# A change to a kernel

A Trainium2 kernel in raw Bass. Each change is traced through the code before it is run; then its result is given, and at the end why.

## The inputs

From the reference program:

~~~python
kernel_name = 'mk_conv_preact_d2_conv_nchw256_49dd4a'
_drawn_inputs = setup_inputs
def setup_inputs(seed: int = 0):
    np.random.seed(seed)
    _w = jnp.asarray
    def _rec_inputs():
        import jax
        import jax.numpy as jnp
        _gk = jax.random.key(seed)
        x = -0.0002023 + 1 * jax.random.normal(jax.random.fold_in(_gk, 1), (8, 256, 56, 56), jnp.float32)
        return x
    x = _rec_inputs()
    def _L0_conv_setup():
        import jax, jax.numpy as jnp
        import numpy as np
        KH, KW = (3, 3)
        PAD = 1
        STRIDE = 1
        IN_CH, OUT_CH = (256, 256)
        SPARSITY = 0.9
        key = jax.random.key(seed)
        kx, kw, km = jax.random.split(key, 3)
        x = jax.random.normal(kx, (8, IN_CH, 56, 56), dtype=jnp.float32)
        in_feats = IN_CH * KH * KW
        w_dense = jax.random.normal(kw, (OUT_CH, in_feats), dtype=jnp.float32) * 0.05
        mask = (jax.random.uniform(km, (OUT_CH, in_feats)) > SPARSITY).astype(jnp.float32)
        weight = w_dense * mask
        return {'x': x, 'weight': weight}
    _L0_conv_all = _L0_conv_setup()
    _L0_conv_in = {k: v for k, v in _L0_conv_all.items() if k in ('weight', )}
    del _L0_conv_all
    def _L1_conv_setup():
        import jax, jax.numpy as jnp
        from jax import lax
        import numpy as np
        WS = 4
        DIM = 8
        HEADS = 32
        TOT = 256
        CIN = 256
        COUT = 256
        NS = 1
        BN_EPS = 1e-05
        def _avg_pool5(x):
            s = lax.reduce_window(x, 0.0, lax.add, (1, 1, 5, 5), (1, 1, 1, 1), [(0, 0), (0, 0), (2, 2), (2, 2)])
            return s / 25.0
        key = jax.random.key(seed)
        k0, k1, k2 = jax.random.split(key, 3)
        B, H, W = (4, 192, 192)
        x = jax.random.normal(k0, (B, CIN, H, W), jnp.float32)
        qkv_w = jax.random.normal(k1, (3 * TOT, CIN), jnp.float32) * 0.02
        proj_w = jax.random.normal(k2, (COUT, TOT * (1 + NS)), jnp.float32) * 0.02
        bn_gamma = jnp.ones((COUT,), jnp.float32)
        bn_beta = jnp.zeros((COUT,), jnp.float32)
        bn_mean = jnp.zeros((COUT,), jnp.float32)
        bn_var = jnp.ones((COUT,), jnp.float32)
        return {'x': x, 'qkv_w': qkv_w, 'proj_w': proj_w, 'bn_gamma': bn_gamma, 'bn_beta': bn_beta, 'bn_mean': bn_mean, 'bn_var': bn_var}
    _L1_conv_all = _L1_conv_setup()
    _L1_conv_in = {k: v for k, v in _L1_conv_all.items() if k in ('qkv_w', 'proj_w', 'bn_gamma', 'bn_beta', 'bn_mean', 'bn_var', )}
    del _L1_conv_all
    return {
        "x": x,
        "L0_conv_weight": _L0_conv_in["weight"],
        "L1_conv_qkv_w": _L1_conv_in["qkv_w"],
        "L1_conv_proj_w": _L1_conv_in["proj_w"],
        "L1_conv_bn_gamma": _L1_conv_in["bn_gamma"],
        "L1_conv_bn_beta": _L1_conv_in["bn_beta"],
        "L1_conv_bn_mean": _L1_conv_in["bn_mean"],
        "L1_conv_bn_var": _L1_conv_in["bn_var"],
    }
def setup_inputs(seed=0):
    import zlib
    import numpy as np
    out = dict(_drawn_inputs(seed))
    spreads = {'L1_conv_bn_gamma': (1.0, 0.6),
     'L1_conv_bn_beta': (0.0, 0.1),
     'L1_conv_bn_mean': (0.0, 0.1),
     'L1_conv_bn_var': (1.0, 0.6)}
    factors = {}
    for name, (base, spread) in spreads.items():
        noise = np.random.default_rng([zlib.crc32(name.encode()), seed]).standard_normal(out[name].shape)
        drawn = base * np.exp(spread * noise) if base else spread * noise
        out[name] = jnp.asarray(drawn.astype(out[name].dtype))
    for name, factor in factors.items():
        out[name] = (out[name] * factor).astype(out[name].dtype)
    return out
~~~

## The kernel

This version passes the check below. Parts that the changes do not touch are left out, as marked.

~~~python
import numpy as np
import concourse.bass as bass
from concourse import mybir
from contextlib import ExitStack
F32 = mybir.dt.float32
F32R = mybir.dt.float32r
ALU = mybir.AluOpType
ACT = mybir.ActivationFunctionType
B, C, H, W = 8, 256, 56, 56
P = 128
KT = C // P
MT = C // P
HW = H * W
TAPS = 3
PADW = W + 2
PRODUCTS = (1, 2, 0, 3)
PARTS = ((0, 0), (0, 1), (1, 0))
PAIRS = W // 2
CONV_H = 14
CONV_CHUNKS = H // CONV_H
CONV_IN = CONV_H + 2
CONV_N = CONV_H * PAIRS
CONV_D = KT * CONV_IN * PAIRS
CONV_STEPS = CONV_CHUNKS * len(PRODUCTS)
XP_STEPS = 2 * CONV_CHUNKS - 1
TAPS_K = KT * TAPS * C
WS = 4
TOK = WS * WS
WIN_PER_ROW = W // WS
ROWS = H // WS
ROW_TOK = WIN_PER_ROW * TOK
NWIN = WIN_PER_ROW // 2
TT = NWIN * TOK
TILES = 2 * ROWS
CHUNKS = TILES // 4
CHUNK = HW // CHUNKS
DIM = 8
G = 2 * C // P
HEADS_G = P // DIM
QUADS = P // 32
HEADS_Q = 32 // DIM
KVW = QUADS * HEADS_Q * (DIM + 1)
QW = HEADS_Q * (DIM + 1)
SLOTS = NWIN + 1
GN_GROUP = C // 32
GN_EPS = 1e-5
BN_EPS = 1e-5
DEN_EPS = 1e-15
POOL_SCALE = 1.0 / 25.0
BATCHES = ((0, 3), (3, 2), (5, 2))
T_A = 4
DMA = 16
CONSTS = 9
BANK_Q = 0
BANK_TA = 1
BANK_KV = 2
BANK_S = (3, 4)
BANK_O = (5, 6, 7)
BANK_TB = 7
BANK_C = ((5, 6), (3, 4))
PLACE = {"act": ((0, 0), (0, 1), (1, 0)), "pool": ((0, 2), (0, 3)), "dve": ((1, 1), (1, 2), (1, 3))}
def build(nc, x, w_conv, w_q, w_kv, w_proj, bn, gavg, pool_m, ident, hmask, vinit, out):
    ctx = ExitStack()
    with ctx:
        def sb(name, shape, dtype=F32):
            return ctx.enter_context(nc.sbuf_tensor(name, shape, dtype))
        def sem(name):
            return ctx.enter_context(nc.semaphore(name))
# ... lines 69 to 71 left out
        wp = sb("wp", [P, G, C])
        bnp = sb("bnp", [P, 4, MT])
        gav = sb("gav", [P, P])
# ... lines 75 to 77 left out
        xs = sb("xs", [P, 2, KT, HW])
        xp = sb("xp", [P, KT, CONV_IN, PADW])
        dp = sb("dp", [P, 2, 2, CONV_D], F32R)
        st0 = sb("st0", [P, KT, CHUNKS, 6])
        st1 = sb("st1", [P, KT, 2 * CONV_CHUNKS, 6])
        mv = sb("mv", [P, KT, 2])
        dev = sb("dev", [P, 8, KT])
        gn0 = sb("gn0", [P, 2, KT])
        gn1 = sb("gn1", [P, 2, KT])
        bni = sb("bni", [P, MT])
        bns = sb("bns", [P, MT])
# ... lines 89 to 103 left out
        at = sb("at", [P, G, 2, ROW_TOK])
        yb = sb("yb", [P, MT, ROW_TOK])
        ps = ctx.enter_context(nc.psum_tensor("ps", [P, 8, 512], F32))
# ... lines 107 to 110 left out
        wouter = xp[:].rearrange("p k y x -> p (k y x)")[:, 0:TAPS_K].rearrange("p (a o) -> p a o", o=C)
        wprod = (wraw[:, :, 0, :], wsum, wraw[:, :, 1, :], wraw[:, :, 2, :])
        x_loaded = sem("x_loaded")
        w_loaded = sem("w_loaded")
        c_loaded = sem("c_loaded")
        ve_loaded = sem("ve_loaded")
        stored = sem("stored")
# ... lines 118 to 125 left out
        proj_done = sem("proj_done")
# ... lines 127 to 129 left out
        placed = {e: sem("placed_" + e) for e in PLACE}
        q_ready = sem("q_ready")
        qraw_ready = sem("qraw_ready")
        at_ready = sem("at_ready")
        y_ready = sem("y_ready")
# ... lines 135 to 138 left out
        conv_added = sem("conv_added")
# ... lines 140 to 145 left out
        gn_step = sem("gn_step")
        gn_var = sem("gn_var")
        st0_done = sem("st0_done")
        st1_done = sem("st1_done")
# ... lines 150 to 160 left out
        out_ready = sem("out_ready")
        block = ctx.enter_context(nc.Block())
        N_ACT, N_POOL, N_DVE = (len(PLACE[e]) for e in ("act", "pool", "dve"))
        def slots(eng, b, slot, last):
            slot(b * TILES - 1, b * ROWS, -1, b, 0, last)
            for t in range(4):
                slot(b * TILES + t, b * ROWS, t, b, 0, last)
            with eng.Fori(1, CHUNKS - 1) as c:
                for t in range(4):
                    slot(b * TILES + c * 4 + t, b * ROWS + c * 2, 4 + t, b, c, last)
            for i in range(TILES - 4, TILES + 3):
                slot(b * TILES + i, b * ROWS + (i // 4) * 2, i, b, i // 4, last)
        def grow(R0, i, r):
            return R0 + (r - (2 * (i // 4) if i >= 0 else 0))
        def lrow(c, i, r):
            return c * 2 + (r - (2 * (i // 4) if i >= 0 else 0))
        def xs_row(par, mt, row, n=ROW_TOK):
            return xs[:, bass.ds(par, 1), mt, bass.ds(row * ROW_TOK, n)]
        def alone(eng, value):
            value = value if isinstance(value, int) else eng.to_reg(value)
            eng.wait_ge(c_loaded, DMA)
            return value
        @block.sync
        def _(sp):
            def load_x(img):
                for kt in range(KT):
                    sp.dma_start(xs[:, bass.ds(img % 2, 1), kt, :],
                                 x[bass.ds(img, 1), kt * P:(kt + 1) * P, :].rearrange("o p n -> p o n")).then_inc(x_loaded, DMA)
            sp.dma_start(wspace[:, 0:TAPS * TAPS_K], w_conv).then_inc(w_loaded, DMA)
            load_x(0)
            for dst, src in ((gav, gavg), (bnp, bn)):
                sp.dma_start(dst[:], src).then_inc(c_loaded, DMA)
            for dst, src in ((wq, w_q), (wkv, w_kv), (wp, w_proj), (poolm, pool_m), (idn, ident), (hm, hmask)):
                sp.dma_start(dst[:], src).then_inc(c_loaded, DMA)
            sp.dma_start(ve[:], vinit).then_inc(c_loaded, DMA)
            sp.wait_ge(c_loaded, CONSTS * DMA)
            sp.wait_ge(x_loaded, KT * DMA)
            sp.wait_ge(w_ready, len(PRODUCTS))
            load_x(1)
            def slot(T, R0, i, b, c, last):
                if i + 1 < TILES:
                    par = (i + 1) % 2
                    sp.wait_ge(vp_ready, alone(sp, T + 2))
                    if i >= 0:
                        sp.wait_ge(ktv_done, alone(sp, 2 * T + 2))
                    for w in range(NWIN):
                        sp.dma_start(ve[w * TOK:(w + 1) * TOK, w].rearrange("p h c -> p (h c)"),
                                     raw[w * TOK:(w + 1) * TOK, par, C:3 * C]).then_inc(ve_loaded, DMA)
                if i % 2 == 0 and 0 <= (i - 4) // 2 < ROWS:
                    r = (i - 4) // 2
                    sp.wait_ge(out_ready, alone(sp, grow(R0, i, r) + 1))
                    row = lrow(c, i, r)
                    for mt in range(MT):
                        sp.dma_start(out[bass.ds(b, 1), mt * P:(mt + 1) * P, bass.ds(row * ROW_TOK, ROW_TOK)]
                                     .rearrange("o p n -> p o n"),
                                     xs_row(b % 2, mt, row)).then_inc(stored, DMA)
            with sp.Fori(0, B - 2) as b:
                slots(sp, b, slot, False)
                sp.wait_ge(stored, alone(sp, (b + 1) * (MT * ROWS * DMA)))
                load_x(b + 2)
            with sp.Fori(B - 2, B) as b:
                slots(sp, b, slot, False)
            sp.wait_ge(stored, B * MT * ROWS * DMA)
        @block.tensor
        def _(pe):
            def conv(img):
                with pe.Fori(0, CONV_CHUNKS) as c:
                    for kk, k in enumerate(PRODUCTS):
                        v = (img * CONV_CHUNKS + c) * len(PRODUCTS) + kk
                        pe.wait_ge(d_low, v + 1)
                        for mt in range(MT):
                            pe.wait_ge(conv_added, 2 * v + mt + 1)
                            n = 0
                            for part_w, part_d in PARTS:
                                for kt in range(KT):
                                    for dy in range(TAPS):
                                        d0 = (kt * CONV_IN + dy) * PAIRS
                                        last = nc.tensor.matmul(
                                            ps[:, BANK_C[kk % 2][mt], 0:CONV_N],
                                            wc[:, part_w, k, kt * TAPS + dy, mt * P:(mt + 1) * P],
                                            dp[:, kk % 2, part_d, d0:d0 + CONV_N],
                                            start=(n == 0), stop=(n == len(PARTS) * KT * TAPS - 1))
                                        n += 1
                            last.then_inc(conv_done, 1)
            def group_sums(n):
                for s in range(2):
                    pe.wait_ge(gn_in, 2 * n + s + 1)
                    src = mv[:, :, 0] if s == 0 else dev[:, 1, :]
                    nc.tensor.matmul(ps[:, BANK_Q, s * KT:(s + 1) * KT], gav[:], src,
                                     start=True, stop=True).then_inc(gsum_done, 1)
            def slot(T, R0, i, b, c, last_image):
                par1, par = (i + 1) % 2, i % 2
# ... lines 253 to 280 left out
                                    ps[32 * g:32 * g + 32, BANK_O[n], (w - w0) * KVW:(w - w0 + 1) * KVW],
                                    qs[:, g, rp, o:o + 2 * TOK], kvb[:, g, w, :], start=True, stop=True)
                        last.then_inc(att_done, 1)
                if i + 1 < TILES:
                    pe.wait_ge(raw_ready, T + 2)
                    nc.tensor.matmul(ps[0:TT, BANK_KV, :], poolm[:], raw[:, par1, 0:2 * C],
                                     start=True, stop=True).then_inc(pool_done, 1)
                if 0 <= i < TILES:
                    for h in range(2):
# ... lines 290 to 311 left out
                if 1 <= i <= TILES:
                    for n, (w0, w1) in enumerate(((0, T_A), (T_A, NWIN))):
                        pe.wait_ge(ao_ready, 3 * T + (n - 1))
                        if n == 0 and i >= 2:
                            pe.wait_ge(at_ready, 2 * T - 3)
                        for w in range(w0, w1):
                            last = nc.tensor.transpose(ps[:, BANK_TA if n == 0 else BANK_TB, (w - w0) * P:(w - w0 + 1) * P],
                                                       ao[:, w, :], idn[:])
                        last.then_inc(tr_done, 1)
                if i % 2 == 0 and 0 <= (i - 4) // 2 < ROWS:
                    r = (i - 4) // 2
                    pe.wait_ge(at_ready, 2 * T - 4)
                    if i == TILES and not last_image:
                        pe.wait_ge(gn_var, 2 * b + 3)
                    if i < TILES:
                        pe.wait_ge(q_ready, grow(R0, i, i // 2) + 1)
                        pe.wait_ge(qraw_ready, grow(R0, i, i // 2) + 1)
                    else:
                        pe.wait_ge(y_ready, grow(R0, i, r))
                    for mt in range(MT):
                        for g in range(G):
                            last = nc.tensor.matmul(ps[:, BANK_Q, mt * ROW_TOK:(mt + 1) * ROW_TOK],
                                                    wp[:, g, mt * P:(mt + 1) * P], at[:, g, r % 2, :],
                                                    start=(g == 0), stop=(g == G - 1))
                    last.then_inc(proj_done, 1)
                if i == TILES - 1 and not last_image:
                    pe.wait_ge(y_ready, grow(R0, i, (i - 5) // 2) + 1)
                    group_sums(2 * b + 2)
            pe.wait_ge(c_loaded, CONSTS * DMA)
            group_sums(0)
            pe.wait_ge(w_ready, len(PRODUCTS))
            conv(0)
            group_sums(1)
            with pe.Fori(0, B - 1) as b:
                slots(pe, b, slot, False)
                conv(b + 1)
                pe.wait_ge(y_ready, (b + 1) * ROWS)
                pe.wait_ge(at_ready, (b + 1) * (2 * TILES))
                group_sums(2 * b + 3)
            slots(pe, B - 1, slot, True)
        @block.scalar
        def _(act):
            def root(n):
                act.wait_ge(gn_var, n + 1)
                nc.scalar.activation(dev[:, 3, :], dev[:, 2, :], ACT.Sqrt).then_inc(root_ready, 1)
            def split(v, kk, first=False):
                act.wait_ge(d_ready, v + 1)
                if not first:
                    act.wait_ge(conv_done, 2 * v - 2)
                nc.scalar.copy(dp[:, kk % 2, 0, :], dt[kk % 2]).then_inc(d_high, 1)
            def split_rest(img):
                with act.Fori(0, CONV_CHUNKS - 1) as c:
                    for kk in range(4):
                        split(img * CONV_STEPS + c * 4 + 2 + kk, kk)
                for kk in (2, 3):
                    split(img * CONV_STEPS + CONV_STEPS - 4 + kk, kk)
            def slot(T, R0, i, b, c, last_image):
# ... lines 369 to 391 left out
                if i % 2 == 1 and i + 1 < TILES:
# ... lines 393 to 399 left out
                    if i >= 1:
                        act.wait_ge(qsum_ready, grow(R0, i, r))
                    nc.scalar.copy(qraw[:], ps[:, BANK_Q, 0:MT * ROW_TOK]).then_inc(qraw_ready, 1)
                if 1 <= i <= TILES:
                    j = i - 1
                    rp, off = (j // 2) % 2, (j % 2) * TT
                    for n, (w0, w1) in enumerate(((0, T_A), (T_A, NWIN))):
                        act.wait_ge(tr_done, 2 * T + (n - 1))
                        src = ps[:, BANK_TA if n == 0 else BANK_TB, 0:(w1 - w0) * P]
                        nc.scalar.copy(
                            at[:, :, rp, off + w0 * TOK:off + w1 * TOK].rearrange("p g (w t) -> p w g t", t=TOK),
                            src.rearrange("p (w g t) -> p w g t", g=G, t=2 * TOK)[:, :, :, 0:TOK]).then_inc(at_ready, 1)
                if i % 2 == 0 and 0 <= (i - 4) // 2 < ROWS:
                    r = (i - 4) // 2
                    act.wait_ge(proj_done, grow(R0, i, r) + 1)
                    if r >= 1:
                        act.wait_ge(out_ready, grow(R0, i, r))
                    for mt in range(MT):
                        last = nc.scalar.activation(yb[:, mt, :], ps[:, BANK_Q, mt * ROW_TOK:(mt + 1) * ROW_TOK],
                                                    ACT.Identity, bias=bns[:, mt:mt + 1], scale=bni[:, mt:mt + 1])
                    last.then_inc(y_ready, 1)
                if i == TILES and not last_image:
                    root(2 * b + 2)
                if i == TILES + 1 and not last_image:
                    for kk in range(2):
                        split((b + 1) * CONV_STEPS + kk, kk)
            act.wait_ge(bn_step, 1)
            nc.scalar.activation(bnt[:, 1, :], bnt[:, 0, :], ACT.Sqrt).then_inc(bn_ready, 1)
            act.wait_ge(w_loaded, DMA)
            for n, k in enumerate((0, 3, 1, 2)):
                if n >= 2:
# ... lines 431 to 437 left out
            act.wait_ge(bn_step, 6)
            act.wait_ge(c_loaded, CONSTS * DMA)
            with act.Fori(0, B - 1) as b:
                slots(act, b, slot, False)
                act.wait_ge(out_ready, (b + 1) * ROWS)
                act.wait_ge(qsum_ready, (b + 1) * ROWS)
                split_rest(b + 1)
                root(2 * b + 3)
            slots(act, B - 1, slot, True)
        @block.vector
        def _(dve):
            def flat(ap):
                return ap.rearrange("p o n -> p (o n)")
            def step(n, k, ins):
                ins.then_inc(gn_step, 1)
                dve.wait_ge(gn_step, 8 * n + k)
            def group_norm_start(n, stats, dst):
                for kt in range(KT):
                    last = nc.vector.bn_aggr(mv[:, kt, :], stats[:, kt, :, :].rearrange("p c s -> p (c s)"))
                last.then_inc(gn_in, 1)
                dve.wait_ge(gn_in, 2 * n + 1)
                dve.wait_ge(gsum_done, 2 * n + 1)
                step(n, 1, nc.vector.tensor_copy(dst[:, 0, :], ps[:, BANK_Q, 0:KT]))
                step(n, 2, nc.vector.tensor_tensor(dev[:, 0, :], mv[:, :, 0], dst[:, 0, :], ALU.subtract))
                step(n, 3, nc.vector.tensor_tensor(dev[:, 7, :], dev[:, 0, :], dev[:, 0, :], ALU.mult))
                nc.vector.tensor_tensor(dev[:, 1, :], dev[:, 7, :], mv[:, :, 1], ALU.add).then_inc(gn_in, 1)
                dve.wait_ge(gsum_done, 2 * n + 2)
                nc.vector.tensor_scalar(dev[:, 2, :], ps[:, BANK_Q, KT:2 * KT], GN_EPS, None,
                                        ALU.add).then_inc(gn_var, 1)
            def group_norm_end(n, dst):
                dve.wait_ge(gn_var, n + 1)
                dve.wait_ge(root_ready, n + 1)
                step(n, 4, nc.vector.reciprocal(dev[:, 4, :], dev[:, 3, :]))
                step(n, 5, nc.vector.tensor_tensor(dev[:, 5, :], dev[:, 4, :], dev[:, 2, :], ALU.mult))
                step(n, 6, nc.vector.tensor_tensor(dev[:, 6, :], dev[:, 5, :], dev[:, 3, :], ALU.add))
                step(n, 7, nc.vector.tensor_scalar(dev[:, 7, :], dev[:, 6, :], 0.5, None, ALU.mult))
                step(n, 8, nc.vector.reciprocal(dst[:, 1, :], dev[:, 7, :]))
            def stats_x(par, c):
                for kt in range(KT):
                    last = nc.vector.bn_stats(st0[:, kt, bass.ds(c, 1), :].rearrange("p o s -> p (o s)"),
                                              flat(xs[:, bass.ds(par, 1), kt, bass.ds(c * CHUNK, CHUNK)]))
                return last
            def fill_xp(par, row, rows, to):
                for kt in range(KT):
                    last = nc.vector.tensor_scalar(
                        xp[:, kt, to:to + rows, 1:W + 1],
                        xs[:, bass.ds(par, 1), kt, bass.ds(row * W, rows * W)].rearrange("p o (y x) -> p (o y) x", x=W),
                        gn0[:, 0, kt:kt + 1], gn0[:, 1, kt:kt + 1], ALU.subtract, ALU.mult)
                return last
            def first_chunk(img, par):
                nc.vector.memset(xp[:, :, 0, :], 0.0)
                fill_xp(par, 0, CONV_IN - 1, 1).then_inc(xp_ready, 1)
# ... lines 490 to 496 left out
            def product_inputs(img, c, kk, first=False):
                if kk == 0:
                    dve.wait_ge(xp_ready, alone(dve, img * XP_STEPS + c * 2 + 1))
                if not first:
                    dve.wait_ge(d_low, alone(dve, (img * CONV_CHUNKS + c) * 4 + kk - 1))
                d = [xp[:, :, :, j:j + W - 1:2].rearrange("p k y x -> p (k y) x") for j in range(4)]
                in0, in1, op = ((d[0], d[2], ALU.subtract), (d[1], d[2], ALU.add),
                                (d[2], d[1], ALU.subtract), (d[1], d[3], ALU.subtract))[PRODUCTS[kk]]
                nc.vector.tensor_tensor(dt[kk % 2].rearrange("p (y x) -> p y x", x=PAIRS),
                                        in0, in1, op).then_inc(d_ready, 1)
            def low_parts(v, kk):
                dve.wait_ge(d_high, v + 1)
                nc.vector.tensor_tensor(dp[:, kk % 2, 1, :], dt[kk % 2], dp[:, kk % 2, 0, :].bitcast(F32),
                                        ALU.subtract).then_inc(d_low, 1)
            def conv_start(img, par):
                first_chunk(img, par)
                product_inputs(img, 0, 0, first=True)
                product_inputs(img, 0, 1, first=True)
                low_parts(img * CONV_STEPS, 0)
            def conv(img):
                par = img % 2
                def chunk(c, left):
                    for kk, k in enumerate(PRODUCTS):
                        v = (img * CONV_CHUNKS + c) * 4 + kk
                        if left or kk < 3:
                            low_parts(v + 1, (kk + 1) % 4)
                        if left and kk == 2:
                            next_chunk(img, par, c, left == 1)
                        if left or kk < 2:
                            product_inputs(img, c + (kk + 2) // 4, (kk + 2) % 4)
                        for mt in range(MT):
                            dve.wait_ge(conv_done, 2 * v + mt + 1)
                            if k != PRODUCTS[0]:
                                dve.wait_ge(conv_added, 2 * v + mt + 3)
                            pair = flat(xs[:, bass.ds(par, 1), mt, bass.ds(c * (CONV_H * W), CONV_H * W)]) \
                                .rearrange("p (n e) -> p n e", e=2)
                            for e, op in {0: ((0, ALU.add),), 1: ((0, ALU.add), (1, ALU.add)),
                                          2: ((0, ALU.add), (1, ALU.subtract)), 3: ((1, ALU.subtract),)}[k]:
                                last = nc.vector.tensor_tensor(pair[:, :, e], pair[:, :, e],
                                                               ps[:, BANK_C[kk % 2][mt], 0:CONV_N], op)
                            last.then_inc(conv_added, 1)
                    for mt in range(MT):
                        dve.wait_ge(conv_added, alone(dve, 2 * v + mt + 5))
                        for half in range(2):
                            last = nc.vector.bn_stats(
                                st1[:, mt, bass.ds(2 * c + half, 1), :].rearrange("p o s -> p (o s)"),
                                flat(xs[:, bass.ds(par, 1), mt, bass.ds(c * (CONV_H * W) + half * CONV_N, CONV_N)]))
                        last.then_inc(st1_done, 1)
                with dve.Fori(0, CONV_CHUNKS - 2) as c:
                    chunk(c, 2)
                chunk(CONV_CHUNKS - 2, 1)
                chunk(CONV_CHUNKS - 1, 0)
                dve.wait_ge(st1_done, alone(dve, (img + 1) * (CONV_CHUNKS * MT)))
# ... lines 550 to 557 left out
            def slot(T, R0, i, b, c, last_image):
# ... lines 559 to 584 left out
                            ao[:, w0:w0 + nw, :].rearrange("p w (h m) -> p w h m", m=DIM), o[:, :, :, 0:DIM],
                            rcp[:, w0:w0 + nw, :].unsqueeze(3).to_broadcast([P, nw, HEADS_G, DIM]),
                            ALU.mult).then_inc(ao_ready, 1)
                if 0 <= i < TILES:
                    for h in range(2):
                        dve.wait_ge(ktv_done, 2 * T + (h + 1))
                        if i >= 1:
# ... lines 592 to 617 left out
                                            qsum[:].rearrange("p (m n) -> p m n", m=MT),
                                            POOL_SCALE, 0.0, ALU.mult, ALU.max).then_inc(qp_ready, 1)
                if not last_image:
                    if i % 4 == 1 and i < TILES:
                        if i == 1:
                            dve.wait_ge(x_loaded, (b + 2) * (KT * DMA))
                        stats_x((b + 1) % 2, c).then_inc(st0_done, 1)
                    if i == TILES - 1:
                        dve.wait_ge(st0_done, alone(dve, (b + 1) * CHUNKS))
                        group_norm_start(2 * b + 2, st0, gn0)
                    if i == TILES:
                        group_norm_end(2 * b + 2, gn0)
                        dve.wait_ge(tr_done, 2 * T)
                        conv_start(b + 1, (b + 1) % 2)
            nc.vector.memset(kvb[:], 0.0).then_inc(set_up, 1)
            nc.vector.memset(qs[:, :, :, ROW_TOK:], 0.0).then_inc(set_up, 1)
            dve.wait_ge(set_up, 2)
            dve.wait_ge(c_loaded, CONSTS * DMA)
            nc.vector.tensor_scalar(bnt[:, 0, :], bnp[:, 3, :], BN_EPS, None, ALU.add).then_inc(bn_step, 1)
            dve.wait_ge(bn_step, 1)
# ... lines 638 to 655 left out
            def w_do(n, ins):
                ins.then_inc(w_step, 1)
                dve.wait_ge(w_step, n)
# ... lines 659 to 670 left out
            nc.vector.memset(xp[:], 0.0).then_inc(set_up, 1)
            dve.wait_ge(x_loaded, KT * DMA)
            for c in range(CHUNKS):
                stats_x(0, c).then_inc(st0_done, 1)
            dve.wait_ge(st0_done, CHUNKS)
            dve.wait_ge(conv_added, 4)
            group_norm_start(0, st0, gn0)
            group_norm_end(0, gn0)
            dve.wait_ge(set_up, 3)
            conv_start(0, 0)
            conv(0)
            group_norm_start(1, st1, gn1)
            group_norm_end(1, gn1)
# ... lines 684 to 690 left out
        def _(pool):
            def slot(T, R0, i, b, c, last_image):
# ... lines 693 to 705 left out
                if i % 2 == 1 and i + 1 < TILES:
# ... lines 707 to 732 left out
                    nc.gpsimd.tensor_tensor(srow[:, :, 1:3, :],
                                            srow[:, :, 0:1, :].to_broadcast([P, MT * WIN_PER_ROW, 2, WS]),
                                            row[:, :, 3:4, :].to_broadcast([P, MT * WIN_PER_ROW, 2, WS]),
                                            ALU.add).then_inc(qsum_ready, 1)
                if i % 2 == 0 and 0 <= (i - 4) // 2 < ROWS:
                    r = (i - 4) // 2
                    pool.wait_ge(y_ready, grow(R0, i, r) + 1)
                    if i < TILES:
                        pool.wait_ge(placed["pool"], N_POOL * (T + 1))
                    for mt in range(MT):
                        xrow = xs_row(b % 2, mt, lrow(c, i, r)) \
                            .rearrange("p o (r w c) -> p (o w) r c", r=WS, c=WS)
                        last = nc.gpsimd.tensor_tensor(
                            xrow, yb[:, mt, :].rearrange("p (w r c) -> p w r c", r=WS, c=WS), xrow, ALU.add)
                    last.then_inc(out_ready, 1)
            with pool.Fori(0, B) as b:
                slots(pool, b, slot, False)
def kernel(x, L0_conv_weight, L1_conv_qkv_w, L1_conv_proj_w, L1_conv_bn_gamma, L1_conv_bn_beta,
           L1_conv_bn_mean, L1_conv_bn_var):
    import concourse.bacc as bacc
    from concourse.bass_utils import run_bass_kernel_spmd
    def channels_first(w, split):
        return np.ascontiguousarray(w.reshape((split, P) + w.shape[1:]).swapaxes(0, 1))
# ... lines 756 to 777 left out
    args = [nc.dram_tensor(n, a.shape, F32, kind="ExternalInput").ap() for n, a in arrays.items()]
    out = nc.dram_tensor("out", (B, C, H, W), F32, kind="ExternalOutput").ap()
# ... lines 780 to 783 left out
~~~

## The check

Each version is built for the chip and then run in the instruction-level simulator with its race detector on. The run must end, and the outputs must be finite and agree with the reference within bounds. A version can fail by a data race, a semaphore race, a deadlock, NaN or inf, wrong values, a read of memory that it has not written, or a refusal by the build. The simulator fills memory that was never written with NaN and refuses most reads of bytes that still belong to an earlier tile.

## Change 1, to the kernel above

~~~diff
--- before.py
+++ after.py
@@ -49,6 +49,7 @@
 POOL_SCALE = 1.0 / 25.0
 BATCHES = ((0, 3), (3, 2), (5, 2))
 T_A = 4
+HEAD = (ROWS - 2) * ROW_TOK
 DMA = 16
 CONSTS = 9
 BANK_Q = 0
@@ -57,6 +58,7 @@
 BANK_S = (3, 4)
 BANK_O = (5, 6, 7)
 BANK_TB = 7
+BANK_G, G0 = 5, 448
 BANK_C = ((5, 6), (3, 4))
 PLACE = {"act": ((0, 0), (0, 1), (1, 0)), "pool": ((0, 2), (0, 3)), "dve": ((1, 1), (1, 2), (1, 3))}
 def build(nc, x, w_conv, w_q, w_kv, w_proj, bn, gavg, pool_m, ident, hmask, vinit, out):
@@ -111,6 +113,7 @@
         wouter = xp[:].rearrange("p k y x -> p (k y x)")[:, 0:TAPS_K].rearrange("p (a o) -> p a o", o=C)
         wprod = (wraw[:, :, 0, :], wsum, wraw[:, :, 1, :], wraw[:, :, 2, :])
         x_loaded = sem("x_loaded")
+        x_tail_loaded = sem("x_tail_loaded")
         w_loaded = sem("w_loaded")
         c_loaded = sem("c_loaded")
         ve_loaded = sem("ve_loaded")
@@ -161,15 +164,19 @@
         out_ready = sem("out_ready")
         block = ctx.enter_context(nc.Block())
         N_ACT, N_POOL, N_DVE = (len(PLACE[e]) for e in ("act", "pool", "dve"))
-        def slots(eng, b, slot, last):
+        def first_slots(b, slot, last):
             slot(b * TILES - 1, b * ROWS, -1, b, 0, last)
             for t in range(4):
                 slot(b * TILES + t, b * ROWS, t, b, 0, last)
+        def later_slots(eng, b, slot, last):
             with eng.Fori(1, CHUNKS - 1) as c:
                 for t in range(4):
                     slot(b * TILES + c * 4 + t, b * ROWS + c * 2, 4 + t, b, c, last)
-            for i in range(TILES - 4, TILES + 3):
+            for i in range(TILES - 4, TILES + 1):
                 slot(b * TILES + i, b * ROWS + (i // 4) * 2, i, b, i // 4, last)
+        def slots(eng, b, slot, last):
+            first_slots(b, slot, last)
+            later_slots(eng, b, slot, last)
         def grow(R0, i, r):
             return R0 + (r - (2 * (i // 4) if i >= 0 else 0))
         def lrow(c, i, r):
@@ -182,12 +189,20 @@
             return value
         @block.sync
         def _(sp):
-            def load_x(img):
+            def load_x(img, part):
+                lo, hi, loaded = ((0, HEAD, x_loaded), (HEAD, HW, x_tail_loaded))[part]
                 for kt in range(KT):
-                    sp.dma_start(xs[:, bass.ds(img % 2, 1), kt, :],
-                                 x[bass.ds(img, 1), kt * P:(kt + 1) * P, :].rearrange("o p n -> p o n")).then_inc(x_loaded, DMA)
+                    sp.dma_start(xs[:, bass.ds(img % 2, 1), kt, lo:hi],
+                                 x[bass.ds(img, 1), kt * P:(kt + 1) * P, lo:hi].rearrange("o p n -> p o n")).then_inc(loaded, DMA)
+            def store_row(b, n, row):
+                sp.wait_ge(out_ready, alone(sp, n + 1))
+                for mt in range(MT):
+                    sp.dma_start(out[bass.ds(b, 1), mt * P:(mt + 1) * P, bass.ds(row * ROW_TOK, ROW_TOK)]
+                                 .rearrange("o p n -> p o n"),
+                                 xs_row(b % 2, mt, row)).then_inc(stored, DMA)
             sp.dma_start(wspace[:, 0:TAPS * TAPS_K], w_conv).then_inc(w_loaded, DMA)
-            load_x(0)
+            load_x(0, 0)
+            load_x(0, 1)
             for dst, src in ((gav, gavg), (bnp, bn)):
                 sp.dma_start(dst[:], src).then_inc(c_loaded, DMA)
             for dst, src in ((wq, w_q), (wkv, w_kv), (wp, w_proj), (poolm, pool_m), (idn, ident), (hm, hmask)):
@@ -195,8 +210,10 @@
             sp.dma_start(ve[:], vinit).then_inc(c_loaded, DMA)
             sp.wait_ge(c_loaded, CONSTS * DMA)
             sp.wait_ge(x_loaded, KT * DMA)
+            sp.wait_ge(x_tail_loaded, KT * DMA)
             sp.wait_ge(w_ready, len(PRODUCTS))
-            load_x(1)
+            load_x(1, 0)
+            load_x(1, 1)
             def slot(T, R0, i, b, c, last):
                 if i + 1 < TILES:
                     par = (i + 1) % 2
@@ -206,20 +223,25 @@
                     for w in range(NWIN):
                         sp.dma_start(ve[w * TOK:(w + 1) * TOK, w].rearrange("p h c -> p (h c)"),
                                      raw[w * TOK:(w + 1) * TOK, par, C:3 * C]).then_inc(ve_loaded, DMA)
-                if i % 2 == 0 and 0 <= (i - 4) // 2 < ROWS:
+                if i % 2 == 0 and 0 <= (i - 4) // 2 < ROWS - 2:
                     r = (i - 4) // 2
-                    sp.wait_ge(out_ready, alone(sp, grow(R0, i, r) + 1))
-                    row = lrow(c, i, r)
-                    for mt in range(MT):
-                        sp.dma_start(out[bass.ds(b, 1), mt * P:(mt + 1) * P, bass.ds(row * ROW_TOK, ROW_TOK)]
-                                     .rearrange("o p n -> p o n"),
-                                     xs_row(b % 2, mt, row)).then_inc(stored, DMA)
+                    store_row(b, grow(R0, i, r), lrow(c, i, r))
+            def last_rows(b):
+                for row in (ROWS - 2, ROWS - 1):
+                    store_row(b, b * ROWS + row, row)
+            first_slots(0, slot, False)
             with sp.Fori(0, B - 2) as b:
-                slots(sp, b, slot, False)
+                later_slots(sp, b, slot, False)
+                sp.wait_ge(stored, alone(sp, (b * ROWS + ROWS - 2) * (MT * DMA)))
+                load_x(b + 2, 0)
+                last_rows(b)
+                first_slots(b + 1, slot, False)
                 sp.wait_ge(stored, alone(sp, (b + 1) * (MT * ROWS * DMA)))
-                load_x(b + 2)
-            with sp.Fori(B - 2, B) as b:
-                slots(sp, b, slot, False)
+                load_x(b + 2, 1)
+            later_slots(sp, B - 2, slot, False)
+            last_rows(B - 2)
+            slots(sp, B - 1, slot, True)
+            last_rows(B - 1)
             sp.wait_ge(stored, B * MT * ROWS * DMA)
         @block.tensor
         def _(pe):
@@ -242,11 +264,11 @@
                                             start=(n == 0), stop=(n == len(PARTS) * KT * TAPS - 1))
                                         n += 1
                             last.then_inc(conv_done, 1)
-            def group_sums(n):
-                for s in range(2):
+            def group_sums(n, steps=(0, 1)):
+                for s in steps:
                     pe.wait_ge(gn_in, 2 * n + s + 1)
                     src = mv[:, :, 0] if s == 0 else dev[:, 1, :]
-                    nc.tensor.matmul(ps[:, BANK_Q, s * KT:(s + 1) * KT], gav[:], src,
+                    nc.tensor.matmul(ps[:, BANK_G, G0 + s * KT:G0 + (s + 1) * KT], gav[:], src,
                                      start=True, stop=True).then_inc(gsum_done, 1)
             def slot(T, R0, i, b, c, last_image):
                 par1, par = (i + 1) % 2, i % 2
@@ -318,25 +340,26 @@
                             last = nc.tensor.transpose(ps[:, BANK_TA if n == 0 else BANK_TB, (w - w0) * P:(w - w0 + 1) * P],
                                                        ao[:, w, :], idn[:])
                         last.then_inc(tr_done, 1)
-                if i % 2 == 0 and 0 <= (i - 4) // 2 < ROWS:
+                if i % 2 == 0 and 0 <= (i - 4) // 2 < ROWS - 2:
                     r = (i - 4) // 2
                     pe.wait_ge(at_ready, 2 * T - 4)
-                    if i == TILES and not last_image:
-                        pe.wait_ge(gn_var, 2 * b + 3)
                     if i < TILES:
                         pe.wait_ge(q_ready, grow(R0, i, i // 2) + 1)
                         pe.wait_ge(qraw_ready, grow(R0, i, i // 2) + 1)
-                    else:
-                        pe.wait_ge(y_ready, grow(R0, i, r))
-                    for mt in range(MT):
-                        for g in range(G):
-                            last = nc.tensor.matmul(ps[:, BANK_Q, mt * ROW_TOK:(mt + 1) * ROW_TOK],
-                                                    wp[:, g, mt * P:(mt + 1) * P], at[:, g, r % 2, :],
-                                                    start=(g == 0), stop=(g == G - 1))
-                    last.then_inc(proj_done, 1)
-                if i == TILES - 1 and not last_image:
-                    pe.wait_ge(y_ready, grow(R0, i, (i - 5) // 2) + 1)
-                    group_sums(2 * b + 2)
+                    project(r % 2)
+                if not last_image and i in (TILES - 3, TILES - 2):
+                    group_sums(2 * b + 2, (i - (TILES - 3),))
+            def project(rp):
+                for mt in range(MT):
+                    for g in range(G):
+                        last = nc.tensor.matmul(ps[:, BANK_Q, mt * ROW_TOK:(mt + 1) * ROW_TOK],
+                                                wp[:, g, mt * P:(mt + 1) * P], at[:, g, rp, :],
+                                                start=(g == 0), stop=(g == G - 1))
+                last.then_inc(proj_done, 1)
+            def last_row(b, row):
+                pe.wait_ge(at_ready, (b + 1) * (2 * TILES))
+                pe.wait_ge(y_ready, b * ROWS + row)
+                project(row % 2)
             pe.wait_ge(c_loaded, CONSTS * DMA)
             group_sums(0)
             pe.wait_ge(w_ready, len(PRODUCTS))
@@ -345,10 +368,13 @@
             with pe.Fori(0, B - 1) as b:
                 slots(pe, b, slot, False)
                 conv(b + 1)
+                last_row(b, ROWS - 2)
+                group_sums(2 * b + 3)
+                last_row(b, ROWS - 1)
                 pe.wait_ge(y_ready, (b + 1) * ROWS)
-                pe.wait_ge(at_ready, (b + 1) * (2 * TILES))
-                group_sums(2 * b + 3)
             slots(pe, B - 1, slot, True)
+            last_row(B - 1, ROWS - 2)
+            last_row(B - 1, ROWS - 1)
         @block.scalar
         def _(act):
             def root(n):
@@ -400,6 +426,8 @@
                     if i >= 1:
                         act.wait_ge(qsum_ready, grow(R0, i, r))
                     nc.scalar.copy(qraw[:], ps[:, BANK_Q, 0:MT * ROW_TOK]).then_inc(qraw_ready, 1)
+                if i == TILES and not last_image:
+                    split((b + 1) * CONV_STEPS, 0)
                 if 1 <= i <= TILES:
                     j = i - 1
                     rp, off = (j // 2) % 2, (j % 2) * TT
@@ -409,20 +437,19 @@
                         nc.scalar.copy(
                             at[:, :, rp, off + w0 * TOK:off + w1 * TOK].rearrange("p g (w t) -> p w g t", t=TOK),
                             src.rearrange("p (w g t) -> p w g t", g=G, t=2 * TOK)[:, :, :, 0:TOK]).then_inc(at_ready, 1)
-                if i % 2 == 0 and 0 <= (i - 4) // 2 < ROWS:
+                if i % 2 == 0 and 0 <= (i - 4) // 2 < ROWS - 2:
                     r = (i - 4) // 2
-                    act.wait_ge(proj_done, grow(R0, i, r) + 1)
-                    if r >= 1:
-                        act.wait_ge(out_ready, grow(R0, i, r))
-                    for mt in range(MT):
-                        last = nc.scalar.activation(yb[:, mt, :], ps[:, BANK_Q, mt * ROW_TOK:(mt + 1) * ROW_TOK],
-                                                    ACT.Identity, bias=bns[:, mt:mt + 1], scale=bni[:, mt:mt + 1])
-                    last.then_inc(y_ready, 1)
-                if i == TILES and not last_image:
+                    batch_norm(grow(R0, i, r), first=(r == 0))
+                if i == TILES - 2 and not last_image:
                     root(2 * b + 2)
-                if i == TILES + 1 and not last_image:
-                    for kk in range(2):
-                        split((b + 1) * CONV_STEPS + kk, kk)
+            def batch_norm(n, first=False):
+                act.wait_ge(proj_done, n + 1)
+                if not first:
+                    act.wait_ge(out_ready, n)
+                for mt in range(MT):
+                    last = nc.scalar.activation(yb[:, mt, :], ps[:, BANK_Q, mt * ROW_TOK:(mt + 1) * ROW_TOK],
+                                                ACT.Identity, bias=bns[:, mt:mt + 1], scale=bni[:, mt:mt + 1])
+                last.then_inc(y_ready, 1)
             act.wait_ge(bn_step, 1)
             nc.scalar.activation(bnt[:, 1, :], bnt[:, 0, :], ACT.Sqrt).then_inc(bn_ready, 1)
             act.wait_ge(w_loaded, DMA)
@@ -439,11 +466,16 @@
             act.wait_ge(c_loaded, CONSTS * DMA)
             with act.Fori(0, B - 1) as b:
                 slots(act, b, slot, False)
-                act.wait_ge(out_ready, (b + 1) * ROWS)
+                split((b + 1) * CONV_STEPS + 1, 1)
                 act.wait_ge(qsum_ready, (b + 1) * ROWS)
                 split_rest(b + 1)
+                batch_norm(b * ROWS + ROWS - 2)
                 root(2 * b + 3)
+                batch_norm(b * ROWS + ROWS - 1)
+                act.wait_ge(out_ready, (b + 1) * ROWS)
             slots(act, B - 1, slot, True)
+            batch_norm(B * ROWS - 2)
+            batch_norm(B * ROWS - 1)
         @block.vector
         def _(dve):
             def flat(ap):
@@ -452,17 +484,23 @@
                 ins.then_inc(gn_step, 1)
                 dve.wait_ge(gn_step, 8 * n + k)
             def group_norm_start(n, stats, dst):
+                channel_stats(n, stats)
+                group_means(n, dst)
+                group_variances(n)
+            def channel_stats(n, stats):
                 for kt in range(KT):
                     last = nc.vector.bn_aggr(mv[:, kt, :], stats[:, kt, :, :].rearrange("p c s -> p (c s)"))
                 last.then_inc(gn_in, 1)
+            def group_means(n, dst):
                 dve.wait_ge(gn_in, 2 * n + 1)
                 dve.wait_ge(gsum_done, 2 * n + 1)
-                step(n, 1, nc.vector.tensor_copy(dst[:, 0, :], ps[:, BANK_Q, 0:KT]))
+                step(n, 1, nc.vector.tensor_copy(dst[:, 0, :], ps[:, BANK_G, G0:G0 + KT]))
                 step(n, 2, nc.vector.tensor_tensor(dev[:, 0, :], mv[:, :, 0], dst[:, 0, :], ALU.subtract))
                 step(n, 3, nc.vector.tensor_tensor(dev[:, 7, :], dev[:, 0, :], dev[:, 0, :], ALU.mult))
                 nc.vector.tensor_tensor(dev[:, 1, :], dev[:, 7, :], mv[:, :, 1], ALU.add).then_inc(gn_in, 1)
+            def group_variances(n):
                 dve.wait_ge(gsum_done, 2 * n + 2)
-                nc.vector.tensor_scalar(dev[:, 2, :], ps[:, BANK_Q, KT:2 * KT], GN_EPS, None,
+                nc.vector.tensor_scalar(dev[:, 2, :], ps[:, BANK_G, G0 + KT:G0 + 2 * KT], GN_EPS, None,
                                         ALU.add).then_inc(gn_var, 1)
             def group_norm_end(n, dst):
                 dve.wait_ge(gn_var, n + 1)
@@ -508,11 +546,6 @@
                 dve.wait_ge(d_high, v + 1)
                 nc.vector.tensor_tensor(dp[:, kk % 2, 1, :], dt[kk % 2], dp[:, kk % 2, 0, :].bitcast(F32),
                                         ALU.subtract).then_inc(d_low, 1)
-            def conv_start(img, par):
-                first_chunk(img, par)
-                product_inputs(img, 0, 0, first=True)
-                product_inputs(img, 0, 1, first=True)
-                low_parts(img * CONV_STEPS, 0)
             def conv(img):
                 par = img % 2
                 def chunk(c, left):
@@ -535,13 +568,14 @@
                                 last = nc.vector.tensor_tensor(pair[:, :, e], pair[:, :, e],
                                                                ps[:, BANK_C[kk % 2][mt], 0:CONV_N], op)
                             last.then_inc(conv_added, 1)
-                    for mt in range(MT):
-                        dve.wait_ge(conv_added, alone(dve, 2 * v + mt + 5))
-                        for half in range(2):
-                            last = nc.vector.bn_stats(
-                                st1[:, mt, bass.ds(2 * c + half, 1), :].rearrange("p o s -> p (o s)"),
-                                flat(xs[:, bass.ds(par, 1), mt, bass.ds(c * (CONV_H * W) + half * CONV_N, CONV_N)]))
-                        last.then_inc(st1_done, 1)
+                            if k == PRODUCTS[-1]:
+                                dve.wait_ge(conv_added, alone(dve, 2 * v + mt + 5))
+                                for half in range(2):
+                                    last = nc.vector.bn_stats(
+                                        st1[:, mt, bass.ds(2 * c + half, 1), :].rearrange("p o s -> p (o s)"),
+                                        flat(xs[:, bass.ds(par, 1), mt,
+                                                bass.ds(c * (CONV_H * W) + half * CONV_N, CONV_N)]))
+                                last.then_inc(st1_done, 1)
                 with dve.Fori(0, CONV_CHUNKS - 2) as c:
                     chunk(c, 2)
                 chunk(CONV_CHUNKS - 2, 1)
@@ -618,17 +652,27 @@
                                             qsum[:].rearrange("p (m n) -> p m n", m=MT),
                                             POOL_SCALE, 0.0, ALU.mult, ALU.max).then_inc(qp_ready, 1)
                 if not last_image:
-                    if i % 4 == 1 and i < TILES:
+                    if (i % 4 == 1 and i < TILES - 4) or i == TILES - 4:
                         if i == 1:
                             dve.wait_ge(x_loaded, (b + 2) * (KT * DMA))
+                        if i == TILES - 4:
+                            dve.wait_ge(x_tail_loaded, (b + 2) * (KT * DMA))
                         stats_x((b + 1) % 2, c).then_inc(st0_done, 1)
+                    if i == TILES - 4:
+                        dve.wait_ge(st0_done, alone(dve, (b + 1) * CHUNKS))
+                        channel_stats(2 * b + 2, st0)
+                    if i == TILES - 3:
+                        group_means(2 * b + 2, gn0)
+                    if i == TILES - 2:
+                        group_variances(2 * b + 2)
                     if i == TILES - 1:
-                        dve.wait_ge(st0_done, alone(dve, (b + 1) * CHUNKS))
-                        group_norm_start(2 * b + 2, st0, gn0)
+                        group_norm_end(2 * b + 2, gn0)
+                        first_chunk(b + 1, (b + 1) % 2)
+                        product_inputs(b + 1, 0, 0, first=True)
                     if i == TILES:
-                        group_norm_end(2 * b + 2, gn0)
+                        low_parts((b + 1) * CONV_STEPS, 0)
                         dve.wait_ge(tr_done, 2 * T)
-                        conv_start(b + 1, (b + 1) % 2)
+                        product_inputs(b + 1, 0, 1, first=True)
             nc.vector.memset(kvb[:], 0.0).then_inc(set_up, 1)
             nc.vector.memset(qs[:, :, :, ROW_TOK:], 0.0).then_inc(set_up, 1)
             dve.wait_ge(set_up, 2)
@@ -671,13 +715,18 @@
             nc.vector.memset(xp[:], 0.0).then_inc(set_up, 1)
             dve.wait_ge(x_loaded, KT * DMA)
             for c in range(CHUNKS):
+                if c == CHUNKS - 1:
+                    dve.wait_ge(x_tail_loaded, KT * DMA)
                 stats_x(0, c).then_inc(st0_done, 1)
             dve.wait_ge(st0_done, CHUNKS)
             dve.wait_ge(conv_added, 4)
             group_norm_start(0, st0, gn0)
             group_norm_end(0, gn0)
             dve.wait_ge(set_up, 3)
-            conv_start(0, 0)
+            first_chunk(0, 0)
+            product_inputs(0, 0, 0, first=True)
+            product_inputs(0, 0, 1, first=True)
+            low_parts(0, 0)
             conv(0)
             group_norm_start(1, st1, gn1)
             group_norm_end(1, gn1)
@@ -734,19 +783,22 @@
                                             srow[:, :, 0:1, :].to_broadcast([P, MT * WIN_PER_ROW, 2, WS]),
                                             row[:, :, 3:4, :].to_broadcast([P, MT * WIN_PER_ROW, 2, WS]),
                                             ALU.add).then_inc(qsum_ready, 1)
-                if i % 2 == 0 and 0 <= (i - 4) // 2 < ROWS:
+                if i % 2 == 0 and 0 <= (i - 4) // 2 < ROWS - 2:
                     r = (i - 4) // 2
-                    pool.wait_ge(y_ready, grow(R0, i, r) + 1)
-                    if i < TILES:
-                        pool.wait_ge(placed["pool"], N_POOL * (T + 1))
-                    for mt in range(MT):
-                        xrow = xs_row(b % 2, mt, lrow(c, i, r)) \
-                            .rearrange("p o (r w c) -> p (o w) r c", r=WS, c=WS)
-                        last = nc.gpsimd.tensor_tensor(
-                            xrow, yb[:, mt, :].rearrange("p (w r c) -> p w r c", r=WS, c=WS), xrow, ALU.add)
-                    last.then_inc(out_ready, 1)
+                    pool.wait_ge(placed["pool"], N_POOL * (T + 1 if i < TILES else T))
+                    add_row(b, grow(R0, i, r), lrow(c, i, r))
+            def add_row(b, n, row):
+                pool.wait_ge(y_ready, n + 1)
+                for mt in range(MT):
+                    xrow = xs_row(b % 2, mt, row).rearrange("p o (r w c) -> p (o w) r c", r=WS, c=WS)
+                    last = nc.gpsimd.tensor_tensor(
+                        xrow, yb[:, mt, :].rearrange("p (w r c) -> p w r c", r=WS, c=WS), xrow, ALU.add)
+                last.then_inc(out_ready, 1)
             with pool.Fori(0, B) as b:
                 slots(pool, b, slot, False)
+                pool.wait_ge(placed["pool"], (b + 1) * (N_POOL * TILES))
+                for row in (ROWS - 2, ROWS - 1):
+                    add_row(b, b * ROWS + row, row)
 def kernel(x, L0_conv_weight, L1_conv_qkv_w, L1_conv_proj_w, L1_conv_bn_gamma, L1_conv_bn_beta,
            L1_conv_bn_mean, L1_conv_bn_var):
     import concourse.bacc as bacc
~~~

### Trace

1. Hunks in order, with TILES=28, ROWS=14, CHUNKS=7, ROW_TOK=224, HW=3136.
- `HEAD` = 12*224 = 2688. `BANK_G, G0` = 5, 448. New semaphore `x_tail_loaded`.
- `slots` is split in two. The tail range now ends at i=28, so slots 29 and 30 go.
- Sync: the x load is split into head and tail, stores of rows 12 and 13 move to `last_rows`, and the image loop is rotated.
- Tensor: group sums move to bank 5, columns 448..451. Projection of rows 12 and 13 moves after the convolution. Group-sum steps sit in slots 25 and 26.
- Scalar: `split` of product 0 moves to slot 28 before the `at` copies, `root` to slot 26, and the last batch norms after `split_rest`.
- Vector: group norm is spread over slots 24..27, `first_chunk` and product 0 move to slot 27, and `bn_stats` moves inside the `mt` loop.
- GpSimd: the last two `add_row` calls follow the slots.

2. Is the head/tail split matched to the readers? CHUNK=448 and 6*448=2688=HEAD. Statistics run at i=1,5,...,21 with c=0..5, all in the head, and at i=24 with c=6, the tail. The first reader waits `x_loaded` (b+2)*32 at i=1, and i=24 waits `x_tail_loaded` (b+2)*32. Each load adds KT*16=32. That makes seven `st0_done` per image, matching `(b + 1) * CHUNKS`.

3. Can a load overwrite xs still in use? At b=0, Sync waits `stored` 12*32=384 after rows 0..11, and only those stores are outstanding, so 384 means all have landed. The head load covers exactly rows 0..11. Rows 12 and 13 are then stored, and the tail load waits 448. At b=1 the thresholds are 26*32=832 and 896, again with nothing later in flight. Those rows were added in place before `out_ready`, after their other uses. For the last two images, `later_slots(sp, B - 2...)`, `last_rows(B - 2)`, `slots(sp, B - 1...)` and `last_rows(B - 1)` store each row once.

4. Could x semaphores be met by another image's increments? Vector's wait for image b+1 at slot 1 of image b precedes every load of image b+2, because that load needs rows 0..11 of image b stored. The tail behaves likewise through slot 24.

5. Does the rotated Sync loop hang? `first_slots(b + 1)` comes after `last_rows(b)`. Row 12 needs conv(b+1), whose x arrived earlier, and the convolution needs nothing from Sync. The tail load for b+2 follows, while Vector asks for it only at slot 24 of image b+1.

6. Late rows, b=0. Tensor runs conv(1), then `last_row(0, 12)` waits `at_ready` 56 and `y_ready` 12, which rows 0..11 supply. Scalar finishes `split_rest`, then `batch_norm(12)` waits `proj_done` 13 and `out_ready` 12. Tensor then runs `group_sums(3)`, and `last_row(0, 13)` waits `y_ready` 13. Scalar's order is batch norm 12, `root(3)`, batch norm 13. GpSimd adds 12 and 13 in order. No cycle results, and Tensor's `y_ready` 14 precedes reuse of bank 0.

7. Do the `at` halves survive? Row 12 is parity 0 and row 13 parity 1. Tile 26, the first into parity 1 for row 13, is transposed in slot 27, after row 11's projection in slot 26. The next image writes `at` only after new transposes, which follow both projections on Tensor.

8. Group norm waits at b=0, n=2. Vector slot 24 raises `gn_in` to 5, Tensor slot 25 waits 5 and raises `gsum_done` to 5, and Vector slot 25 waits 5 then raises `gn_in` to 6. Tensor slot 26 waits 6, and Vector slot 26 waits `gsum_done` 6 and raises `gn_var` to 3. Scalar slot 26 runs `root(2)` waiting 3, and Vector slot 27 waits `root_ready` 3. Tensor's slot 26 sum follows its projection and does not wait for `root`. The chain moves forward, and `gn_step` values 8n+1..8n+8 stay in order.

9. Does the new PSUM place overlap data? Attention output in bank 5 holds at most 3 windows of KVW=4*4*9=144, so 432 columns. The convolution uses 392. Columns 448..451 are disjoint and inside 512. Each group-sum or attention matmul starts and stops in itself, so clearing written-bits of the bank cuts no open accumulation. Convolution groups are closed when the sums run, since `gn_in` follows the statistics.

10. Can bank 5 be touched by two engines at once? The Trainium skill's PSUM page says a Tensor write and a Vector read in one bank and quadrant collide even at other columns. At Tensor's write in slot 25, transposes already waited `ao_ready` 3T, so Vector's attention reads are over. The reverse side is open: Vector reads 448..449 at the end of its slot 25, while Tensor may go on to slot 26's attention writes in bank 5. No printed Tensor wait names that read; the attention's own waits are in the left-out part of `slot`. The same holds for `group_variances` against slot 27. This stays a risk, neither shown nor closed.

11. The group sums after conv(b+1) are safer. After them Tensor writes bank 0, and bank 5 is next used by attention, which depends on Vector's placements of the next image, after both reads.

12. Does the convolution start still chain? Vector slot 27 writes product 0 and `d_ready`=v+1. Scalar slot 28 splits it, waiting `conv_done` 2v-2, which is past. Vector slot 28 does attention output first, then `low_parts` waits `d_high`. It then waits `tr_done` 2T before product 1. Scalar splits product 1 after the slots. Tensor's slot 28 transposes need only `ao_ready`, given earlier. There is no cycle. Where `dt[0]` lies is left out, so whether it needed the old `tr_done` wait cannot be read; product 1 keeps that wait.

13. `bn_stats` in the `mt` loop: `conv_added` begins at 4, so after the add for (v, mt) it is 2v+mt+5, exactly the waited value. `PRODUCTS[-1]` is 3, the last product. Two `st1_done` per chunk gives 8 per image, as before.

14. Startup: the last statistics chunk of image 0 waits `x_tail_loaded` 32, and Sync waits it before image 1. The inlined start keeps the old order. GpSimd's `placed["pool"]` wait of (b+1)*2*28 equals all of its increments.

15. Weighing: counts, thresholds and orders close throughout, and no printed path hangs or reads unwritten data. The riskiest new access is `ps[:, BANK_G, G0:G0 + KT]` read by Vector in slot 25. Its address is closed by `BANK_G, G0 = 5, 448` beyond column 432, but its bank-level order against the next attention is not visible. The forecast is a pass, with a PSUM bank conflict as the main rival.

Verdict before the run: it passes the check (chance of passing: 60 in 100).

### Result

The version failed with a data race.

~~~text
RaceCondition: Single-core race (core 0)
READ(st0) without proper synchronization with prior op WRITE(st0) which is DVE instruction #643, but this READ is only synchronized with DVE instructions through #638.
Prior Instruction I-6134 : DVE BNStats out=[dt.float32@st0_set+36:[[84, 128], [1, 6]]] in=[dt.float32@xs_set:R[DVE_tmp_6139][[12544, 128], [1, 448]]] 
Current Instruction I-6152 : DVE BNStatsAggregate wait:S[st0_done]>=R[DVE_tmp_6148] out=[dt.float32@mv_set:[[4, 128], [1, 2]]] in=[dt.float32@st0_set:[[84, 128], [1, 42]]] 
~~~

## Trying a fix

The message sets the write of `st0_set+36`, chunk 6 of kt 0, DVE instruction #643, against the `bn_aggr` that reads all 42 values of kt 0; the read is synchronized only through #638. Its wait is `st0_done` >= `(b + 1) * CHUNKS`. Startup already raises the semaphore seven times for image 0, and each image b adds seven for image b+1, so at b=0 the wait asks for 7 while the statistics end at 14. It was always one image low. Before, statistics stood in slot 25 and the aggregate in slot 27, with other waits between. The change runs `channel_stats` straight after `stats_x` in slot 24, which exposes it. Step 2 wrongly accepts the threshold. The repair must count both: `(b + 2) * CHUNKS`. The `st1_done` wait `(img + 1) * (CONV_CHUNKS * MT)` and both x thresholds are right.

~~~diff
--- before.py
+++ after.py
@@ -660,5 +660,5 @@
                         stats_x((b + 1) % 2, c).then_inc(st0_done, 1)
                     if i == TILES - 4:
-                        dve.wait_ge(st0_done, alone(dve, (b + 1) * CHUNKS))
+                        dve.wait_ge(st0_done, alone(dve, (b + 2) * CHUNKS))
                         channel_stats(2 * b + 2, st0)
                     if i == TILES - 3:
~~~

The new threshold equals every `st0_done` increment issued by then, 14 at b=0 and 56 at b=6, so the wait covers chunk 6 and can be met by work already issued on Vector. No order between engines changes. The remaining risk is a fault hidden behind this one: the bank 5 order between group-sum reads and attention writes, or the storage of `dt[0]`, since both rest on left-out lines. A pass is more likely than not. Chance of passing: 84 in 100.

The patched version failed with a data race.

~~~text
PsumBankConflict: PSUM bank conflict (core 0): PE WRITE(ps) and the earlier DVE READ(ps) both use PSUM bank 5, partitions 0-31, and nothing orders them: the earlier instruction is DVE instruction #664 and engine PE is only synchronized with DVE instructions through #663. Two engines may not access one 2048-byte PSUM bank within the same 32-partition quadrant at the same time, reads included and whether or not their bytes overlap (here partitions 0-127 on DVE and 0-31 on PE): the bank is one single-ported RAM per partition and the hardware does not arbitrate. On trn2 the NEFF runs to completion and NRT reports TRAINIUM_NC_ERROR_TYPE_PSUM_COLLISION (NRT_EXEC_COMPLETED_WITH_ERR, code 1004), a colliding read can return corrupted data and a colliding Activation or DVE write is mostly dropped; measured for every pairing of a PE write, an Activation read or write and a DVE read or write in one block, clean across quadrants and across banks. Order the two with a semaphore wait, or put them on different banks. (neuron-cc's scheduler fences such pairs, in a pass concourse does not run; Tile se
~~~

### A second try, on top of the first

The first fault is gone; the new message is a second one that it hid, the risk that step 10 left open. PE writes `ps` bank 5 on partitions 0-31, the `32 * g` slices of an attention output, while DVE #664 reads partitions 0-127 of that bank; PE is ordered only through #663. The read is likely the `tensor_copy` that opens `group_means` in slot 25, and the write slot 26's attention. `BANK_G, G0 = 5, 448` brought this about: separate columns do not separate a bank. In slot 25 Tensor only issues the sum, and waits for `gn_in` 2n+2 after slot 26's attention. `group_variances` in slot 26 has the same gap before slot 27. Tensor must wait after each sum for its reader: `gn_in` 4b+6, then `gn_var` 2b+3. After the convolution, the means read is already fenced.

~~~diff
--- before.py
+++ after.py
@@ -350,4 +350,8 @@
                 if not last_image and i in (TILES - 3, TILES - 2):
                     group_sums(2 * b + 2, (i - (TILES - 3),))
+                    if i == TILES - 3:
+                        pe.wait_ge(gn_in, 4 * b + 6)
+                    else:
+                        pe.wait_ge(gn_var, 2 * b + 3)
             def project(rp):
                 for mt in range(MT):
~~~

With n = 2b+2, `gn_in` reaches 2n+2 = 4b+6 only after the means read, and `gn_var` reaches n+1 = 2b+3 with the variance read, so both attention writes to bank 5 come later. Each reader waits for a sum already issued. The new risk is a deadlock, if Vector's left-out work in slot 25 or 26 needed Tensor's next slot; the printed waits name the same slot or earlier ones. A further hidden race in the late rows or `dt[0]` remains possible. Chance of passing: 82 in 100.

The patched version passed the check.

The run confirms both repairs under the check, though neither new Tensor wait was tested alone; the patched version was not run on a chip. The patch cures the faults and gives up some of Tensor's running ahead. "Tensor must wait after each sum for its reader" is too strict: waiting just before the next conflicting bank 5 write would do. `gn_step` 8n+1 already marks the means read. Which read and slot collided was partly guessed from left-out lines.

## Why change 1 failed

Two rules decide the case. The Trainium skill's VectorE page says that the DRAIN does not make a same-engine read-after-write safe. It also measured that one intervening Vector op removes the staleness, and here one other Vector instruction lies between each write and its read. Harm on a chip from the first fault is therefore unclear (not run). Before the change, waits between statistics and aggregate, such as `dve.wait_ge(ktv_done, 2 * T + (h + 1))`, likely carried the order through other engines.

The second rule is the Trainium skill's PSUM page: accesses by two engines need order per bank and quadrant, whatever the columns. Before the change the sums lay in `BANK_Q`, away from the attention banks `BANK_O`, and `pe.wait_ge(gn_var, 2 * b + 3)` held back the projection that next wrote bank 0.

The trace in hindsight. The forecast was wrong, although its main rival, the PSUM bank conflict, was real. Step 2 went wrong: "That makes seven `st0_done` per image, matching `(b + 1) * CHUNKS`." It counted increments per image but left out those of the startup loop `for c in range(CHUNKS)`, printed in the kernel before the run. Step 8 then began its chain at `gn_in` without asking what ordered `channel_stats` after the statistics.

Step 14 looked at that startup loop but never carried its total forward, and step 15's "counts, thresholds and orders close throughout" was false. Step 12's "need only `ao_ready`" was also too strong: Tensor's slot 28 transposes wait for `at_ready` 2T-3 too, which Scalar's slot 27 copies supply, so this slip did no harm.

Step 10's bank 5 suspicion was borne out by the second run, once the first fault was mended. It named the missing Tensor wait and left it open; its matching worry over `group_variances` was mended in the patched version too, but no run showed that pair by itself.

To carry over. When a change moves a wait next to its producer on the same engine, recompute the semaphore's value at that point, startup increments included, and check that the threshold needs the last increment. A slack threshold may have been covered only by other waits in between. When a change moves data into a shared PSUM bank, find what orders each access before the next one by another engine in the same bank and quadrant, in both directions, directly or through other engines, since separate columns give no protection.
